# A change to a kernel

A Trainium2 kernel in raw Bass. Each change is traced through the code before it is run; then its result is given, and at the end why.

## The inputs

From the reference program:

~~~python
kernel_name = 'mk_decoder_postln_d1_seqx_r8_9a57c4'
~~~

The reference program's inputs, by name, type and shape:

~~~text
x: float32 [2, 256, 512]
ctx_4096: float32 [2, 512, 512]
L0_attn_ln_w: float32 [512]
L0_attn_ln_b: float32 [512]
L0_attn_Wq: float32 [512, 512]
L0_attn_Wk: float32 [128, 512]
L0_attn_Wv: float32 [128, 512]
L0_attn_Wo: float32 [512, 512]
L0_xattn_x1_scale: float32 [1]
L0_xattn_x1_zp: float32 [1]
L0_xattn_x2_scale: float32 [1]
L0_xattn_x2_zp: float32 [1]
L0_ffn_gate_qweight: int32 [64, 1376]
L0_ffn_gate_scales: float32 [4, 1376]
L0_ffn_gate_qzeros: int32 [4, 172]
L0_ffn_gate_g_idx: int32 [512]
L0_ffn_up_qweight: int32 [64, 1376]
L0_ffn_up_scales: float32 [4, 1376]
L0_ffn_up_qzeros: int32 [4, 172]
L0_ffn_up_g_idx: int32 [512]
L0_ffn_down_qweight: int32 [172, 512]
L0_ffn_down_scales: float32 [10, 512]
L0_ffn_down_qzeros: int32 [10, 64]
L0_ffn_down_g_idx: int32 [1376]
~~~

## The kernel

This version passes the check below. Parts that the changes do not touch are left out, as marked.

~~~python
from contextlib import ExitStack
import concourse.bass as bass
from concourse import mybir
F32, BF16, FP16, I32 = mybir.dt.float32, mybir.dt.bfloat16, mybir.dt.float16, mybir.dt.int32
ALU, ACT, AX = mybir.AluOpType, mybir.ActivationFunctionType, mybir.AxisListType
P = 128
B, S, D = 2, 256, 512
TILES = B * S // P
TPB = S // P
DC = D // P
HEADS, KV, DH = 32, 8, 16
REP = HEADS // KV
QKC = (HEADS + KV) * DH // P
WQ, WK, WV = 0, HEADS * DH, (HEADS + KV) * DH
WALL = (HEADS + 2 * KV) * DH
HALF = P // 2
QKW = P + HALF
SET = 8
SETS = HEADS // SET
PAIRS = SET // 2
KROWS = 4 * DH + 2
INTER = 1376
FC = -(-INTER // P)
GU, GD = D // P, INTER // P
MAGIC = 12582912.0
QB = 127.0
LN_EPS = 1e-5
ACT_MIN = 1e-5
PIECES = [(0, 512), (512, 512), (1024, INTER - 1024)]
def fwidth(j):
    return min(P, INTER - j * P)
def down_rows(j):
    if j < 8:
        return j, 8
    if j < 10:
        return 1024 + (j - 8), 2
    return 1280, 1
def gather_units():
    return [("gu", (m, c, p)) for p in range(len(PIECES)) for m in (1, 0) for c in range(DC)] + \
           [("down", j) for j in range(FC)]
def post_steps(b):
    return [(k, b) for k in ("attn_max", "attn_round", "attn_T", "attn_proj", "attn_ln", "ln_round", "ln_T",
                             "ctx_mm", "ctx_ln", "x2_T")]
SLOTS = B * SETS * PAIRS
MAX_LEAD = 8
SPLIT_END_AT = 4
CTX_REST_AT = 12
GU_SLOTS = 16
POST_FIRST, POST_END = 2, 8
DOWN_FIRST = 4
FFN_FIRST, FFN_EARLY = 8, 8
FILL = (1, 1, 0, 2, 1, 1, 1, 1, 1, 2)
DOWN_EARLY = 1
DOWN_CUTS = [(0, 4), (4, 8), (8, FC)]
def spread(steps, first, last):
    return [(first + n * (last - first) // len(steps), step) for n, step in enumerate(steps)]
def make_plan():
    ctx = [("ctx_op", (b, part, k)) for b in range(B) for part in range(2) for k in range(4)]
    plan = [("const", 0), ("wsum", 0), ("ln1_stats", 0), ("ln1", 0), ("xqT", 0), ("xqT", 1), ("ln1_stats", 1),
            ("wscale", 0), ("ln1", 1)] + ctx[:3] + [("xqT", 2)] + ctx[3:4] + [("xqT", 3)] + ctx[4:10] + \
# ... lines 61 to 74 left out
    def max_steps(first, last):
        out = []
        for kind, (s, q, pair) in maxima[first:last]:
            out.append((kind, (s, q, pair)))
            if (q, pair) == (0, 0) and s >= 1:
                out.append(("maxT", s - 1))
            if pair == PAIRS - 1:
                out.append(("max_end", (s, q)))
        if first < len(maxima) <= last:
            out.append(("maxT", B * SETS - 1))
        return out
    extra = {z: [] for z in range(SLOTS + 1)}
    gather = gather_units()
    gu, down = gather[:6 * 4], gather[6 * 4:]
# ... lines 89 to 92 left out
    ffn = [("ffn", (0, j)) for j in range(FC)]
    for z, step in spread(ffn[:FFN_EARLY], half + FFN_FIRST, SLOTS):
        extra[z].append(step)
    ffn = ffn[FFN_EARLY:]
# ... lines 97 to 114 left out
            plan += ms[:1] + st + e[:1] + ms[1:] + values + e[1:]
        if z in (8, 9):
            plan += [("ctx_sum", z - 8)]
    plan += [("pv", SLOTS // 2 - 1), ("norm", B * SETS - 1)]
    post = post_steps(1)
    fill = ffn[:]
    for u in range(TPB):
# ... lines 122 to 130 left out
    return split_units(plan)
def split_units(plan):
    out, late = [], []
    for step in plan:
# ... lines 135 to 146 left out
def decoder_layer(nc, x, ctx, wT, woT, ln_w, ln_b, qscal, gidx, sc_all, zq_all, qg, qu, qd, cst, shifts, out):
    plan = make_plan()
    with ExitStack() as stack:
        def sb(name, shape, dt):
            return stack.enter_context(nc.sbuf_tensor(name, shape, dt))
        def sem(name):
            return stack.enter_context(nc.semaphore(name))
# ... lines 154 to 157 left out
        region_a = sb("region_a", [P, FC * 2 * S], F32)
        w_raw = region_a[:, 0:DC * WALL].rearrange("p (c n) -> p c n", c=DC)
        wo_raw = region_a[:, DC * WALL:DC * (WALL + D)].rearrange("p (c n) -> p c n", c=DC)
        s_f32 = region_a[:, 0:INTER]
        s_rest = region_a[:, INTER:2 * INTER]
        s_part = region_a[:, 2 * INTER:2 * INTER + INTER // 2].bitcast(BF16)
        hT = region_a[:, 0:FC * S].rearrange("p (j t) -> p j t", j=FC)
        tern = sb("tern", [P, DC * (QKC * QKW + P)], BF16)
        w_qk = tern[:, 0:DC * QKC * QKW].rearrange("p (k n) -> p k n", n=QKW)
        w_v = tern[:, DC * QKC * QKW:DC * (QKC * QKW + P)].rearrange("p (c n) -> p c n", c=DC)
# ... lines 168 to 171 left out
        w_f32 = region_a[:, FC * 2 * S - 2 * D - 128:FC * 2 * S - 128].rearrange("p (a n) -> p a n", a=2)
        w_down = [region_a[:, FC * S + j * D:FC * S + (j + 1) * D] for j in range(DOWN_EARLY)] + \
# ... lines 174 to 200 left out
        ident = sb("ident", [P, P], F32)
# ... lines 202 to 208 left out
        small = sb("small", [P, 64], F32)
# ... lines 210 to 218 left out
        gate_act = trig
        rowcode = probs_flat[:, 2 * D:2 * D + 3 * P].rearrange("p (m r) -> p m r", m=3)
        zq = probs_flat[:, 2 * D + 3 * P:2 * D + 3 * P + INTER // 8].bitcast(I32)
        ones = probs_flat[:, 2 * D - P:2 * D]
        diag = probs_flat[:, 0:TILES * P].rearrange("p (u t) -> p u t", u=TILES)
        w_abs = probs_flat[:, DC * D:2 * DC * D].rearrange("p (c n) -> p c n", c=DC)
        def w_halves(m, c, piece):
            n0, nn = PIECES[piece]
            both = w_gu[:, m, c, n0:n0 + nn].bitcast(FP16)
            return both[:, 0:nn], both[:, nn:2 * nn]
        def tmp16(u):
            return tmp[:, u, 0, 0:D // 2].bitcast(BF16)
        magic = small[:, 0:1]
        half_neg = small[:, 1:2]
# ... lines 233 to 240 left out
        off1, off2, ss = small[:, 26:27], small[:, 27:28], small[:, 28:29]
        ss_off1, ss_off2, ss_off12 = small[:, 29:30], small[:, 30:31], small[:, 31:32]
        r_term = small[:, 32:36]
        s_max, s_top = small[:, 41:42], small[:, 42:43]
        s_bits = small[:, 43:46].bitcast(I32)
        power = small[:, 46:48]
        row_power, gate_half, gate_up_half = small[:, 48:49], small[:, 49:50], small[:, 50:51]
        is_gu = small[:, 52:54]
        st_bank = stack.enter_context(nc.psum_tensor("st_bank", [P, 4, 512], F32))
        dve_bank = [stack.enter_context(nc.psum_tensor(f"dve_bank{i}", [P, 512], F32)) for i in range(2)]
        pv_bank = stack.enter_context(nc.psum_tensor("pv_bank", [P, 512], F32))
        act_bank = stack.enter_context(nc.psum_tensor("act_bank", [P, 512], F32))
# ... lines 253 to 259 left out
        bank_full, bank_free = sem("bank_full"), sem("bank_free")
# ... lines 261 to 276 left out
        high_w, low_w = sem("high_w"), sem("low_w")
        smax_ready, power_ready, x2_halved, x2_split = sem("smax_ready"), sem("power_ready"), sem("x2_halved"), sem("x2_split")
        s_powered = sem("s_powered")
        onehotT_ready, srows_ready = sem("onehotT_ready"), sem("srows_ready")
        x1_ready, x1_scaled, x1_rounded, x1_cast = sem("x1_ready"), sem("x1_scaled"), sem("x1_rounded"), sem("x1_cast")
        x2_ready = sem("x2_ready")
        tanh_ready, h_ready = sem("tanh_ready"), sem("h_ready")
        turned_ready, high_ready = sem("turned_ready"), sem("high_ready")
        s_split, s_rest_ready = sem("s_split"), sem("s_rest_ready")
        z_ints_ready, z_ready = sem("z_ints_ready"), sem("z_ready")
        unpacked, nib_ready = sem("unpacked"), sem("nib_ready")
# ... lines 288 to 290 left out
        scratch = nc.dram_tensor("qk_scratch", [B, QKC, 2, P, S], FP16, kind="Internal").ap()
        units = gather_units()
        qk_steps = [i for kind, i in plan if kind == "qk"]
        st_items, n = {}, 0
        for kind, i in plan:
# ... lines 296 to 299 left out
        for kind, i in plan:
# ... lines 301 to 307 left out
        def wait_taken(eng, item):
            eng.wait_ge(pair_free[item % 2], item // 2 + 1)
        def wait_exp(eng, n, part):
            wait_taken(eng, st_items["st", (n, part)])
# ... lines 312 to 314 left out
        for kind, i in plan:
# ... lines 316 to 319 left out
        def unit_size(unit):
            kind, i = unit
            return (P, PIECES[i[2]][1]) if kind == "gu" else (fwidth(i), D)
        class Ring:
            def __init__(self, slots):
                self.n, self.slots = 0, slots
            def fill(self, eng, free):
                if self.n >= self.slots:
                    eng.wait_ge(free, self.n - self.slots + 1)
                self.n += 1
                return (self.n - 1) % self.slots
            def take(self, eng, full):
                self.n += 1
                eng.wait_ge(full, self.n)
                return (self.n - 1) % self.slots
        class Pairs:
            def __init__(self):
                self.n = 0
            def fill(self, pe):
                if self.n >= 2:
                    pe.wait_ge(pair_free[self.n % 2], self.n // 2)
                self.n += 1
                return (self.n - 1) % 2
            def take(self, eng=None):
                self.n += 1
                if eng is not None:
                    eng.wait_ge(pair_full, self.n)
                return (self.n - 1) % 2
# ... lines 348 to 410 left out
        def _(pe):
            ring, aring, pairs = Ring(2), Ring(1), Pairs()
            rows = [0]
            def transpose_rows(k, t=None):
                if t is None:
                    rows[0] += 1
                    pe.wait_ge(rowq_ready, rows[0])
                else:
                    pe.wait_ge(x1_cast, t + 1)
                aring.fill(pe, abank_done)
                dst = act_bank[:, 0:D // 2].bitcast(BF16)
                src = tmp16(k)
                for c in range(DC):
                    last = pe.transpose(dst[:, c * P:(c + 1) * P], src[:, c * P:(c + 1) * P], ident16[:, :])
                last.then_inc(abank_full, 1)
            for kind, i in plan:
# ... lines 427 to 457 left out
                if kind == "scale_power" and i == 1:
                    pe.wait_ge(smax_ready, 1)
                    k = ring.fill(pe, bank_free)
                    pe.matmul(dve_bank[k][0:1, 0:2 * GU], s_max[0:2 * GU, :], ident[0:2 * GU, 0:2 * GU],
                              start=True, stop=True).then_inc(bank_full, 1)
                if kind == "scale_power" and i == 2:
                    pe.wait_ge(smax_ready, 2)
                    k = ring.fill(pe, bank_free)
                    pe.matmul(dve_bank[k][:, 0:2], ones[0:1, :], s_bits[0:1, 1:3].bitcast(F32),
                              start=True, stop=True).then_inc(bank_full, 1)
                if kind == "ctx_sum":
                    pe.wait_ge(ctx_ready, 2 * (i + 1))
# ... lines 470 to 482 left out
                if kind == "max":
                    s, q, pair = i
                    b, h0 = s // SETS, SET * (s % SETS)
                    if q == 0 and pair == 0 and s % SETS < 2:
                        pe.wait_ge(stack_ready[b][s % SETS], 16 * (8 if s % SETS == 0 else 4))
                    k = ring.fill(pe, bank_free)
                    for e in range(2):
# ... lines 490 to 596 left out
                if kind == "ffn":
# ... lines 598 to 600 left out
                    if j % 4 == 0:
                        pe.wait_ge(low_w, 2 * DC * (j // 4 + 1))
                    if j == 0:
                        pe.wait_ge(x2_split, TPB * (b + 1))
# ... lines 605 to 615 left out
                if kind == "down_mm":
                    b, u, cut = i
                    j0, j1 = DOWN_CUTS[cut]
                    if u == 0:
                        pe.wait_ge(h_ready, FC * b + j1)
                        if b == 0:
                            for j in range(j0, j1):
                                wait_taken(pe, st_items["down", j])
                    if cut == 0 and b == 0:
                        if u == 0:
                            pe.wait_ge(oT_ready, B * SETS)
                        else:
                            pe.wait_ge(down_free, u)
                    if cut == 0 and b > 0:
                        down_k = ring.fill(pe, bank_free)
                    bank = dve_bank[down_k] if b > 0 else pv_bank
                    for j in range(j0, j1):
                        w = fwidth(j)
                        last = pe.matmul(bank[:, :], hT[0:w, j, u * P:(u + 1) * P], w_down[j][0:w, :],
                                         start=(j == 0), stop=(j == FC - 1))
                    if j1 == FC:
                        last.then_inc(bank_full if b > 0 else down_full, 1)
        @block.scalar
        def _(act):
            aring, pairs = Ring(1), Pairs()
            rows_scaled = [0]
            def scale_rows(src):
                for u in range(TPB):
                    rows_scaled[0] += 1
                    act.wait_ge(norm_ready, rows_scaled[0])
                    act.activation(tmp[:, u, 1, :], src(u), ACT.Copy, scale=amax[:, u, 2:3]).then_inc(scaled_ready, 1)
            def evacuate_rows(t):
                aring.take(act, abank_full)
                act.activation(rowT[:, :, t * P:(t + 1) * P],
                               act_bank[:, 0:D // 2].bitcast(BF16).rearrange("p (c t) -> p c t", c=DC),
                               ACT.Copy).then_inc(abank_done, 1)
            def cast(n):
                kk, nn = unit_size(units[n])
                act.wait_ge(unpacked, n + 1)
                if n >= 2:
                    wait_taken(act, st_items[units[n - 2]])
                act.activation(nib16[0:kk, n % 2, 0:nn], nibbles[0:kk, n % 2, 0:nn], ACT.Copy).then_inc(nib_ready, 1)
            for j in range(SET):
                act.dma_start(trig[j::SET, :, :].rearrange("d a t -> d (a t)"), cst[0:DH, P:P + 2 * S]).then_inc(in_trig, 16)
            for kind, i in plan:
                if kind == "wsum":
# ... lines 662 to 668 left out
                if kind == "wscale":
# ... lines 670 to 674 left out
                    act.activation(turned[:, :, QKC - 1, :, :], raw[:, :, QKC - 1, :, :], ACT.Copy, scale=wscale[:, 1:2])
                    act.activation(w_raw[:, :, WV:WALL], w_raw[:, :, WV:WALL], ACT.Copy, scale=wscale[:, 2:3]).then_inc(w_scaled, 1)
                    act.activation(wo_raw, wo_raw, ACT.Copy, scale=wscale[:, 3:4]).then_inc(w_scaled, 1)
                if kind == "xqT":
                    evacuate_rows(i)
                if kind == "qk":
                    b, c = i
                    n = qk_steps.index(i)
                    act.wait_ge(turned_ready, n + 1)
                    act.activation(qk_halves[b][:, c, 0, :], tmp[:, n % 2, 1, 0:S], ACT.Copy).then_inc(high_ready, 1)
                if kind == "v":
                    aring.take(act, abank_full)
# ... lines 687 to 706 left out
                if kind == "onehots":
                    n0, n1 = 8 * i, min(19, 8 * i + 8)
                    aring.take(act, abank_full)
                    act.activation(onehot[:, n0:n1, :],
                                   act_bank[:, :].bitcast(BF16).rearrange("p (k r) -> p k r", r=P)[:, 0:n1 - n0, :],
                                   ACT.Copy).then_inc(abank_done, 1)
                if kind == "split":
                    act.wait_ge(in_sc, 32)
                    act.wait_ge(power_ready, 1)
                    act.activation(s_f32[0:96, :], s_f32[0:96, :], ACT.Copy, scale=row_power[0:96, :]).then_inc(s_powered, 1)
                    act.wait_ge(s_powered, 1)
                    act.activation(s_rows[0:32, :], s_f32[0:32, :], ACT.Copy).then_inc(s_split, 1)
                    act.activation(s_part[0:96, :], s_f32[0:96, :], ACT.Copy).then_inc(s_split, 1)
                if kind == "split_end":
                    act.wait_ge(s_rest_ready, 1)
                    act.activation(s_rows[32:64, :], s_rest[32:64, :], ACT.Copy).then_inc(s_split, 1)
                    act.activation(s_part[64:96, :], s_rest[64:96, :], ACT.Copy).then_inc(s_split, 1)
                    cast(0)
                if kind == "pre":
# ... lines 726 to 728 left out
                    if n >= 2:
                        wait_taken(act, st_items[units[n - 2]])
                    act.activation(nib16[0:kk, n % 2, 0:nn], st_bank[0:kk, 2 * a, 0:nn], ACT.Copy).then_inc(centred_ready, 1)
                    if n + 1 < len(units):
                        cast(n + 1)
                    if n >= 1 and units[n - 1][0] == "gu":
                        wait_taken(act, st_items[units[n - 1]])
                        act.activation(w_halves(*units[n - 1][1])[0], w_f32[:, (n - 1) % 2, 0:unit_size(units[n - 1])[1]],
                                       ACT.Copy).then_inc(high_w, 1)
                if kind == "maxT":
                    s = i
                    aring.take(act, abank_full)
                    if s >= 2:
                        act.wait_ge(m_stacked[s % 2], 32 * (s // 2))
                    act.activation(maxT[:, s % 2, :], act_bank[0:2 * SET, 0:S // 2].bitcast(FP16), ACT.Copy).then_inc(abank_done, 1)
                if kind == "st":
                    n, part = i
# ... lines 746 to 751 left out
                if kind == "pv" and i % TPB == TPB - 1:
                    s = i // TPB
                    act.wait_ge(probs_used, i + 1)
                    if s >= 2:
                        act.wait_ge(attn_ready, s - 1)
                    act.activation(oT[:, s % 2, :], pv_bank[:, :], ACT.Copy).then_inc(oT_ready, 1)
                if kind == "attn_max":
                    scale_rows(lambda u: attn[:, u, :])
# ... lines 760 to 774 left out
                if kind == "x2_T":
                    for u in range(TPB):
                        t = TPB * i + u
                        aring.take(act, abank_full)
                        act.activation(tmp[:, u, 0, :], act_bank[:, :], ACT.Copy).then_inc(abank_done, 1)
                    for u in range(TPB):
                        t = TPB * i + u
                        act.wait_ge(abank_done, taken["x2_T", i, u])
                        act.activation(x2_high[:, :, t * P:(t + 1) * P], tmp[:, u, 0, :].rearrange("p (c t) -> p c t", c=DC),
                                       ACT.Copy).then_inc(x2_halved, 1)
                if kind == "ffn":
                    b, j = i
                    n = b * FC + j
                    w = fwidth(j)
                    act.wait_ge(bank_full, ffn_items[i] + 1)
                    if n >= 2:
                        act.wait_ge(h_ready, n - 1)
                    act.activation(gate_act[0:w, n % 2, :], dve_bank[ffn_items[i] % 2][0:w, 0:S], ACT.Tanh,
                                   scale=gate_half[0:w, :]).then_inc(tanh_ready, 1)
        @block.gpsimd
        def _(pool):
            n = 0
            steps = [0]
            def done(ins):
                steps[0] += 1
                ins.then_inc(pool_step, 1)
                pool.wait_ge(pool_step, steps[0])
            done(pool.memset(v_rows[:, :, :, :], 0.0))
            pool.memset(v_rows[:, :, :, DH:DH + 1], 1.0).then_inc(v_cleared, 1)
            pool.wait_ge(v_cleared, 1)
            pool.memset(qk_stack[4 * DH:KROWS, :, HEADS:, :], -1.0).then_inc(rows_cleared, 1)
            pool.wait_ge(rows_cleared, 1)
            pool.wait_ge(const_ready, 1)
            for kind, i in plan:
                if kind in ("ln1_stats", "attn_proj", "ctx_mm", "down_out"):
                    for t in [TPB * i[0] + i[1]] if kind == "down_out" else range(TPB * i, TPB * i + TPB):
                        n += 1
                        pool.wait_ge(var_ready, n)
                        pool.tensor_tensor(rstd[:, t:t + 1], mv[:, t, 2:3], half_neg, ALU.pow).then_inc(rstd_ready, 1)
                        pool.wait_ge(rstd_ready, n)
                if kind == "pre" and units.index(i) >= 1 and units[units.index(i) - 1][0] == "gu":
                    k = units.index(i) - 1
                    high, low = w_halves(*units[k][1])
                    pool.wait_ge(high_w, k + 1)
                    pool.tensor_tensor(low, w_f32[:, k % 2, 0:unit_size(units[k])[1]], high, ALU.subtract).then_inc(low_w, 1)
                    pool.wait_ge(low_w, k + 1)
                if kind == "indices":
                    pool.wait_ge(in_s, 80)
                    f = gixf
                    done(pool.tensor_copy(f[:, 0, :], gix[:, :]))
                    gu_cols, d_cols = slice(0, 2 * DC), slice(2 * DC, 19)
                    for cols, g in ((gu_cols, GU), (d_cols, GD)):
                        done(pool.tensor_scalar(f[:, 1, cols], f[:, 0, cols], 0.0, float(g), ALU.is_lt, ALU.mult))
                    done(pool.tensor_tensor(f[:, 2, :], f[:, 0, :], f[:, 1, :], ALU.add))
                    for cols, g in ((gu_cols, GU), (d_cols, GD)):
                        done(pool.tensor_scalar(f[:, 0, cols], f[:, 2, cols], 0.0, float(g - 1), ALU.max, ALU.min))
                    for k in range(19):
                        done(pool.tensor_scalar(onehotT[:, k, :], rowcode[:, 0 if k < DC else 1 if k < 2 * DC else 2, :],
                                                f[:, 0, k:k + 1], None, ALU.is_equal))
                    pool.sem_inc(onehotT_ready, 1)
                    done(pool.memset(s_rows[96:P, :].bitcast(F32), 0.0))
                    done(pool.memset(z_rows[0:96, :].bitcast(F32), 0.0))
                if kind == "split":
                    pool.wait_ge(s_split, 2)
                    pool.tensor_tensor(s_rest[0:96, :], s_f32[0:96, :], s_part[0:96, :], ALU.subtract).then_inc(s_rest_ready, 1)
                    pool.wait_ge(s_rest_ready, 1)
                if kind == "ints":
                    pool.wait_ge(z_ints_ready, 1)
                    z = z_int[96:P, :, :]
                    for dst, src in ((z_rows[96:P, 0:1024].rearrange("p (v i) -> p v i", v=8), z[:, :, 0:128]),
                                     (z_rows[96:P, 1024:1280].rearrange("p (c i r) -> p r c i", c=2, r=4),
                                      z[:, :, 128:160].rearrange("p (r c) i -> p r c i", c=2)),
                                     (z_rows[96:P, 1280:INTER].rearrange("p (i v) -> p v i", v=8), z[:, :, 160:172])):
                        done(pool.tensor_scalar(dst, src, -1.0, -1.0, ALU.mult, ALU.add))
                    pool.sem_inc(z_ready, 1)
                if kind == "split_end":
                    pool.wait_ge(s_split, 4)
                    pool.tensor_tensor(s_rows[64:96, :], s_rest[64:96, :], s_part[64:96, :], ALU.subtract).then_inc(srows_ready, 1)
                    pool.wait_ge(srows_ready, 1)
        @block.vector
        def _(dve):
            ring = Ring(2)
            steps, lns, scaled = [0], [0], [0]
            def link(*instructions):
                for ins in instructions:
                    steps[0] += 1
                    ins.then_inc(dve_step, 1)
                dve.wait_ge(dve_step, steps[0])
            def statistics(tiles):
                link(*[dve.bn_stats(stats[:, t, 0:6], state[:, t, :]) for t in tiles])
                link(*[dve.bn_aggr(mv[:, t, 0:2], stats[:, t, 0:6]) for t in tiles])
                for t in tiles:
                    dve.tensor_scalar(mv[:, t, 2:3], mv[:, t, 1:2], LN_EPS, None, ALU.add).then_inc(var_ready, 1)
                lns[0] += len(tiles)
            def normalise(tiles):
                dve.wait_ge(rstd_ready, lns[0])
                link(*[dve.tensor_scalar(state[:, t, :], state[:, t, :], mv[:, t, 0:1], rstd[:, t:t + 1],
                                         ALU.subtract, ALU.mult) for t in tiles])
# ... lines 873 to 886 left out
            def quantise_rows(tiles, src):
                link(*[dve.tensor_reduce(amax[:, u, 0:1], src(u), AX.X, ALU.max, apply_absolute_value=True) for u in range(TPB)])
                link(*[dve.tensor_scalar(row_s[:, t, 0:1], amax[:, u, 0:1], ACT_MIN, 1.0 / QB, ALU.max, ALU.mult)
                       for u, t in enumerate(tiles)])
            for kind, i in plan:
# ... lines 892 to 961 left out
                if kind in ("qk", "qk_end"):
# ... lines 963 to 971 left out
                    if n >= 1:
                        b, c = qk_steps[n - 1]
                        dve.wait_ge(high_ready, n)
                        dve.tensor_tensor(qk_halves[b][:, c, 1, :], tmp[:, (n - 1) % 2, 1, 0:S], qk_halves[b][:, c, 0, :],
                                          ALU.subtract).then_inc(halves_ready, 1)
                    if kind == "qk":
                        dve.wait_ge(bank_free, ring.n)
                        if n >= 2:
                            dve.wait_ge(halves_ready, n - 1)
                        dve.tensor_tensor(tmp[:, n % 2, 1, 0:S], rot[:, 0:S], rot[:, S:2 * S], ALU.add).then_inc(turned_ready, 1)
                if kind == "scale_power" and i == 0:
                    dve.wait_ge(in_sc, 32)
                    dve.tensor_reduce(s_max[0:2 * GU, :], s_f32[0:2 * GU, :], AX.X, ALU.max,
                                      apply_absolute_value=True).then_inc(smax_ready, 1)
                if kind == "scale_power" and i == 1:
                    k = ring.take(dve, bank_full)
                    dve.tensor_reduce(s_top[0:1, :], dve_bank[k][0:1, 0:2 * GU], AX.X, ALU.max).then_inc(bank_free, 1)
                    dve.wait_ge(bank_free, ring.n)
                    link(dve.tensor_scalar(s_top[0:1, :], s_top[0:1, :], 2.0 ** -50, None, ALU.max))
                    link(dve.tensor_scalar(s_bits[0:1, 0:1], s_top[0:1, :].bitcast(I32), 23, None, ALU.logical_shift_right))
                    link(dve.tensor_scalar(s_bits[0:1, 1:2], s_bits[0:1, 0:1], -1, 262, ALU.mult, ALU.add),
                         dve.tensor_scalar(s_bits[0:1, 2:3], s_bits[0:1, 0:1], -8, None, ALU.add))
                    dve.tensor_scalar(s_bits[0:1, 1:3], s_bits[0:1, 1:3], 23, None, ALU.logical_shift_left).then_inc(smax_ready, 1)
                if kind == "scale_power" and i == 2:
                    k = ring.take(dve, bank_full)
                    dve.tensor_copy(power, dve_bank[k][:, 0:2]).then_inc(bank_free, 1)
                    dve.wait_ge(bank_free, ring.n)
                    dve.scalar_tensor_tensor(out=row_power, in0=is_gu[:, 0:1], scalar=power[:, 0:1], in1=is_gu[:, 1:2],
                                             op0=ALU.mult, op1=ALU.add).then_inc(power_ready, 1)
                    link(dve.tensor_scalar(gate_half, power[:, 1:2], 0.5, None, ALU.mult))
                    link(dve.tensor_tensor(gate_up_half, gate_half, power[:, 1:2], ALU.mult))
                if kind == "ctx_sum":
                    b = i
                    if b == 0:
                        dve.wait_ge(halves_ready, len(qk_steps))
                    k = ring.take(dve, bank_full)
                    dve.tensor_scalar(corr[:, b, :], dve_bank[k][:, :], ss_off1, ss_off12, ALU.mult, ALU.add).then_inc(bank_free, 1)
                if kind == "ints":
                    dve.wait_ge(in_sc, 32)
# ... lines 1011 to 1021 left out
                if kind == "max":
                    s, q, pair = i
                    k = ring.take(dve, bank_full)
                    dve.tensor_reduce(mrow[:, q, 0, 2 * pair:2 * pair + 2],
                                      dve_bank[k][:, :].rearrange("p (e k) -> p e k", e=2), AX.X, ALU.max).then_inc(bank_free, 1)
                if kind == "max_end":
                    s, q = i
# ... lines 1029 to 1031 left out
                    link(dve.tensor_tensor(mhalf[:, q, 0, :], mrow[:, q, 0, :], mrow[:, q, 0, :], ALU.max))
                    dve.tensor_tensor(mhalf[:, q, 1, :], mrow[:, q, 0, :], mhalf[:, q, 0, :], ALU.subtract).then_inc(m_ready, 1)
                    dve.wait_ge(m_ready, TPB * s + q + 1)
                if kind in ("gu", "down"):
                    n = units.index((kind, i))
                    kk, nn = unit_size(units[n])
                    if i == (0, 0, 0):
                        dve.wait_ge(ctx_ready, 2 * B)
                    dst = w_f32[:, n % 2, 0:nn] if kind == "gu" else w_down[i][0:kk, :]
                    if kind == "down" and i == DOWN_EARLY:
                        wait_exp(dve, SLOTS // 2 // B - 1, 0)
                        wait_exp(dve, SLOTS // 2 // B - 1, 1)
                    item = st_items[kind, i]
                    a = item % 2
                    dve.wait_ge(centred_ready, n + 1)
                    if kind == "gu" and n >= 2:
                        dve.wait_ge(low_w, n - 1)
                    dve.tensor_tensor(dst, nib16[0:kk, n % 2, 0:nn], st_bank[0:kk, 2 * a + 1, 0:nn],
                                      ALU.mult).then_inc(pair_free[a], 1)
# ... lines 1051 to 1095 left out
                if kind == "ctx_mm":
# ... lines 1097 to 1101 left out
                    for t in tiles:
                        k = ring.take(dve, bank_full)
                        dve.scalar_tensor_tensor(out=state[:, t, :], in0=dve_bank[k][:, :], scalar=ss, in1=state[:, t, :],
                                                 op0=ALU.mult, op1=ALU.add).then_inc(bank_free, 1)
                    dve.wait_ge(bank_free, ring.n)
                    statistics(tiles)
# ... lines 1108 to 1111 left out
                if kind == "x2_T":
                    for u in range(TPB):
                        t = TPB * i + u
                        dve.wait_ge(x2_halved, t + 1)
                        dve.tensor_tensor(x2_low[:, :, t * P:(t + 1) * P], tmp[:, u, 0, :].rearrange("p (c t) -> p c t", c=DC),
                                          x2_high[:, :, t * P:(t + 1) * P], ALU.subtract).then_inc(x2_split, 1)
                if kind == "ffn":
                    b, j = i
# ... lines 1120 to 1122 left out
                    dve.wait_ge(tanh_ready, n + 1)
                    g = gate_act[0:w, n % 2, :]
                    link(dve.scalar_tensor_tensor(out=g, in0=g, scalar=1.0, in1=dve_bank[k][0:w, 0:S], op0=ALU.add, op1=ALU.mult))
                    link(dve.scalar_tensor_tensor(out=hT[0:w, j, :], in0=g, scalar=gate_up_half[0:w, :], in1=dve_bank[k][0:w, S:2 * S],
                                                  op0=ALU.mult, op1=ALU.mult))
                    dve.sem_inc(h_ready, 1)
                    dve.sem_inc(bank_free, 1)
                if kind == "down_out":
# ... lines 1131 to 1135 left out
                    else:
                        src, freed = dve_bank[ring.take(dve, bank_full)], bank_free
                    row = state[:, t, :].rearrange("p (i v) -> p v i", v=8)
                    dve.tensor_tensor(row, row, src[:, :].rearrange("p (v i) -> p v i", v=8), ALU.add).then_inc(freed, 1)
                    dve.wait_ge(freed, u + 1 if b == 0 else ring.n)
                    statistics([t])
                    normalise([t])
                    dve.sem_inc(out_ready, 1)
def kernel(**inputs):
# ... lines 1145 to 1148 left out
    def pack(m):
        return np.ascontiguousarray(m.reshape(-1, P, m.shape[1]).transpose(1, 0, 2))
# ... lines 1151 to 1178 left out
        row = part % 32 - r0
# ... lines 1180 to 1206 left out
    args = [nc.dram_tensor(n, v.shape, mybir.dt.from_np(v.dtype), kind="ExternalInput").ap() for n, v in arrays.items()]
    out = nc.dram_tensor("out", (B, S, D), F32, kind="ExternalOutput").ap()
# ... lines 1209 to 1212 left out
~~~

## The check

Each version is built for the chip and then run in the instruction-level simulator with its race detector on. The run must end, and the outputs must be finite and agree with the reference within bounds. A version can fail by a data race, a semaphore race, a deadlock, NaN or inf, wrong values, a read of memory that it has not written, or a refusal by the build. The simulator fills memory that was never written with NaN and refuses most reads of bytes that still belong to an earlier tile.

## Change 1, to the kernel above

~~~diff
--- before.py
+++ after.py
@@ -23,6 +23,7 @@
 FC = -(-INTER // P)
 GU, GD = D // P, INTER // P
 MAGIC = 12582912.0
+H_DOWN, H_UP = 2.0 ** -29, 2.0 ** 29
 QB = 127.0
 LN_EPS = 1e-5
 ACT_MIN = 1e-5
@@ -115,7 +116,7 @@
             plan += ms[:1] + st + e[:1] + ms[1:] + values + e[1:]
         if z in (8, 9):
             plan += [("ctx_sum", z - 8)]
-    plan += [("pv", SLOTS // 2 - 1), ("norm", B * SETS - 1)]
+    plan += [("pv", SLOTS // 2 - 1), ("norm", B * SETS - 1), ("last_high", 0)]
     post = post_steps(1)
     fill = ffn[:]
     for u in range(TPB):
@@ -161,7 +162,8 @@
         s_f32 = region_a[:, 0:INTER]
         s_rest = region_a[:, INTER:2 * INTER]
         s_part = region_a[:, 2 * INTER:2 * INTER + INTER // 2].bitcast(BF16)
-        hT = region_a[:, 0:FC * S].rearrange("p (j t) -> p j t", j=FC)
+        h_high, h_low = (region_a[:, n * FC * S // 2:(n + 1) * FC * S // 2].bitcast(FP16).rearrange("p (j t) -> p j t", j=FC)
+                         for n in range(2))
         tern = sb("tern", [P, DC * (QKC * QKW + P)], BF16)
         w_qk = tern[:, 0:DC * QKC * QKW].rearrange("p (k n) -> p k n", n=QKW)
         w_v = tern[:, DC * QKC * QKW:DC * (QKC * QKW + P)].rearrange("p (c n) -> p c n", c=DC)
@@ -226,6 +228,11 @@
             n0, nn = PIECES[piece]
             both = w_gu[:, m, c, n0:n0 + nn].bitcast(FP16)
             return both[:, 0:nn], both[:, nn:2 * nn]
+        def down_halves(j):
+            both = w_down[j][0:fwidth(j), :].bitcast(FP16)
+            return both[:, 0:D], both[:, D:2 * D]
+        def unit_halves(unit):
+            return w_halves(*unit[1]) if unit[0] == "gu" else down_halves(unit[1])
         def tmp16(u):
             return tmp[:, u, 0, 0:D // 2].bitcast(BF16)
         magic = small[:, 0:1]
@@ -241,10 +248,11 @@
         off1, off2, ss = small[:, 26:27], small[:, 27:28], small[:, 28:29]
         ss_off1, ss_off2, ss_off12 = small[:, 29:30], small[:, 30:31], small[:, 31:32]
         r_term = small[:, 32:36]
-        s_max, s_top = small[:, 41:42], small[:, 42:43]
-        s_bits = small[:, 43:46].bitcast(I32)
-        power = small[:, 46:48]
-        row_power, gate_half, gate_up_half = small[:, 48:49], small[:, 49:50], small[:, 50:51]
+        s_max, s_top = small[:, 41:42], small[:, 42:44]
+        s_bits = small[:, 44:50].bitcast(I32)
+        power = small[:, 54:58]
+        row_power, gate_half, out_scale = small[:, 58:59], small[:, 59:60], small[:, 60:61]
+        down_power = small[:, 61:62]
         is_gu = small[:, 52:54]
         st_bank = stack.enter_context(nc.psum_tensor("st_bank", [P, 4, 512], F32))
         dve_bank = [stack.enter_context(nc.psum_tensor(f"dve_bank{i}", [P, 512], F32)) for i in range(2)]
@@ -281,6 +289,7 @@
         x1_ready, x1_scaled, x1_rounded, x1_cast = sem("x1_ready"), sem("x1_scaled"), sem("x1_rounded"), sem("x1_cast")
         x2_ready = sem("x2_ready")
         tanh_ready, h_ready = sem("tanh_ready"), sem("h_ready")
+        h_halved, h_split = sem("h_halved"), sem("h_split")
         turned_ready, high_ready = sem("turned_ready"), sem("high_ready")
         s_split, s_rest_ready = sem("s_split"), sem("s_rest_ready")
         z_ints_ready, z_ready = sem("z_ints_ready"), sem("z_ready")
@@ -458,12 +467,13 @@
                 if kind == "scale_power" and i == 1:
                     pe.wait_ge(smax_ready, 1)
                     k = ring.fill(pe, bank_free)
-                    pe.matmul(dve_bank[k][0:1, 0:2 * GU], s_max[0:2 * GU, :], ident[0:2 * GU, 0:2 * GU],
+                    groups = 2 * GU + GD
+                    pe.matmul(dve_bank[k][0:1, 0:groups], s_max[0:groups, :], ident[0:groups, 0:groups],
                               start=True, stop=True).then_inc(bank_full, 1)
                 if kind == "scale_power" and i == 2:
                     pe.wait_ge(smax_ready, 2)
                     k = ring.fill(pe, bank_free)
-                    pe.matmul(dve_bank[k][:, 0:2], ones[0:1, :], s_bits[0:1, 1:3].bitcast(F32),
+                    pe.matmul(dve_bank[k][:, 0:4], ones[0:1, :], s_bits[0:1, 2:6].bitcast(F32),
                               start=True, stop=True).then_inc(bank_full, 1)
                 if kind == "ctx_sum":
                     pe.wait_ge(ctx_ready, 2 * (i + 1))
@@ -617,10 +627,9 @@
                     b, u, cut = i
                     j0, j1 = DOWN_CUTS[cut]
                     if u == 0:
-                        pe.wait_ge(h_ready, FC * b + j1)
+                        pe.wait_ge(h_split, FC * b + j1)
                         if b == 0:
-                            for j in range(j0, j1):
-                                wait_taken(pe, st_items["down", j])
+                            pe.wait_ge(low_w, len(units) - FC + j1)
                     if cut == 0 and b == 0:
                         if u == 0:
                             pe.wait_ge(oT_ready, B * SETS)
@@ -631,8 +640,11 @@
                     bank = dve_bank[down_k] if b > 0 else pv_bank
                     for j in range(j0, j1):
                         w = fwidth(j)
-                        last = pe.matmul(bank[:, :], hT[0:w, j, u * P:(u + 1) * P], w_down[j][0:w, :],
-                                         start=(j == 0), stop=(j == FC - 1))
+                        tokens = slice(u * P, (u + 1) * P)
+                        high, low = down_halves(j)
+                        for n, (lhs, rhs) in enumerate(((h_high, high), (h_high, low), (h_low, high))):
+                            last = pe.matmul(bank[:, :], lhs[0:w, j, tokens], rhs,
+                                             start=(j == 0 and n == 0), stop=(j == FC - 1 and n == 2))
                     if j1 == FC:
                         last.then_inc(bank_full if b > 0 else down_full, 1)
         @block.scalar
@@ -655,6 +667,13 @@
                 if n >= 2:
                     wait_taken(act, st_items[units[n - 2]])
                 act.activation(nib16[0:kk, n % 2, 0:nn], nibbles[0:kk, n % 2, 0:nn], ACT.Copy).then_inc(nib_ready, 1)
+            def high_part(n):
+                kk, nn = unit_size(units[n])
+                wait_taken(act, st_items[units[n]])
+                if units[n] == ("down", DOWN_EARLY):
+                    wait_exp(act, SLOTS // 2 // B - 1, 0)
+                    wait_exp(act, SLOTS // 2 // B - 1, 1)
+                act.activation(unit_halves(units[n])[0], w_f32[0:kk, n % 2, 0:nn], ACT.Copy).then_inc(high_w, 1)
             for j in range(SET):
                 act.dma_start(trig[j::SET, :, :].rearrange("d a t -> d (a t)"), cst[0:DH, P:P + 2 * S]).then_inc(in_trig, 16)
             for kind, i in plan:
@@ -731,10 +750,10 @@
                     act.activation(nib16[0:kk, n % 2, 0:nn], st_bank[0:kk, 2 * a, 0:nn], ACT.Copy).then_inc(centred_ready, 1)
                     if n + 1 < len(units):
                         cast(n + 1)
-                    if n >= 1 and units[n - 1][0] == "gu":
-                        wait_taken(act, st_items[units[n - 1]])
-                        act.activation(w_halves(*units[n - 1][1])[0], w_f32[:, (n - 1) % 2, 0:unit_size(units[n - 1])[1]],
-                                       ACT.Copy).then_inc(high_w, 1)
+                    if n >= 1:
+                        high_part(n - 1)
+                if kind == "last_high":
+                    high_part(len(units) - 1)
                 if kind == "maxT":
                     s = i
                     aring.take(act, abank_full)
@@ -788,9 +807,11 @@
                     w = fwidth(j)
                     act.wait_ge(bank_full, ffn_items[i] + 1)
                     if n >= 2:
-                        act.wait_ge(h_ready, n - 1)
+                        act.wait_ge(h_split, n - 1)
                     act.activation(gate_act[0:w, n % 2, :], dve_bank[ffn_items[i] % 2][0:w, 0:S], ACT.Tanh,
                                    scale=gate_half[0:w, :]).then_inc(tanh_ready, 1)
+                    act.wait_ge(h_ready, n + 1)
+                    act.activation(h_high[0:w, j, :], gate_act[0:w, n % 2, :], ACT.Copy).then_inc(h_halved, 1)
         @block.gpsimd
         def _(pool):
             n = 0
@@ -799,6 +820,12 @@
                 steps[0] += 1
                 ins.then_inc(pool_step, 1)
                 pool.wait_ge(pool_step, steps[0])
+            def low_part(n):
+                kk, nn = unit_size(units[n])
+                high, low = unit_halves(units[n])
+                pool.wait_ge(high_w, n + 1)
+                pool.tensor_tensor(low, w_f32[0:kk, n % 2, 0:nn], high, ALU.subtract).then_inc(low_w, 1)
+                pool.wait_ge(low_w, n + 1)
             done(pool.memset(v_rows[:, :, :, :], 0.0))
             pool.memset(v_rows[:, :, :, DH:DH + 1], 1.0).then_inc(v_cleared, 1)
             pool.wait_ge(v_cleared, 1)
@@ -812,12 +839,16 @@
                         pool.wait_ge(var_ready, n)
                         pool.tensor_tensor(rstd[:, t:t + 1], mv[:, t, 2:3], half_neg, ALU.pow).then_inc(rstd_ready, 1)
                         pool.wait_ge(rstd_ready, n)
-                if kind == "pre" and units.index(i) >= 1 and units[units.index(i) - 1][0] == "gu":
-                    k = units.index(i) - 1
-                    high, low = w_halves(*units[k][1])
-                    pool.wait_ge(high_w, k + 1)
-                    pool.tensor_tensor(low, w_f32[:, k % 2, 0:unit_size(units[k])[1]], high, ALU.subtract).then_inc(low_w, 1)
-                    pool.wait_ge(low_w, k + 1)
+                if kind == "pre" and units.index(i) >= 1:
+                    low_part(units.index(i) - 1)
+                if kind == "last_high":
+                    low_part(len(units) - 1)
+                if kind == "ffn":
+                    b, j = i
+                    k, w = b * FC + j, fwidth(j)
+                    pool.wait_ge(h_halved, k + 1)
+                    pool.tensor_tensor(h_low[0:w, j, :], gate_act[0:w, k % 2, :], h_high[0:w, j, :], ALU.subtract).then_inc(h_split, 1)
+                    pool.wait_ge(h_split, k + 1)
                 if kind == "indices":
                     pool.wait_ge(in_s, 80)
                     f = gixf
@@ -981,25 +1012,29 @@
                         dve.tensor_tensor(tmp[:, n % 2, 1, 0:S], rot[:, 0:S], rot[:, S:2 * S], ALU.add).then_inc(turned_ready, 1)
                 if kind == "scale_power" and i == 0:
                     dve.wait_ge(in_sc, 32)
-                    dve.tensor_reduce(s_max[0:2 * GU, :], s_f32[0:2 * GU, :], AX.X, ALU.max,
+                    dve.tensor_reduce(s_max[0:2 * GU + GD, :], s_f32[0:2 * GU + GD, :], AX.X, ALU.max,
                                       apply_absolute_value=True).then_inc(smax_ready, 1)
                 if kind == "scale_power" and i == 1:
                     k = ring.take(dve, bank_full)
-                    dve.tensor_reduce(s_top[0:1, :], dve_bank[k][0:1, 0:2 * GU], AX.X, ALU.max).then_inc(bank_free, 1)
+                    link(dve.tensor_reduce(s_top[0:1, 0:1], dve_bank[k][0:1, 0:2 * GU], AX.X, ALU.max))
+                    dve.tensor_reduce(s_top[0:1, 1:2], dve_bank[k][0:1, 2 * GU:2 * GU + GD], AX.X, ALU.max).then_inc(bank_free, 1)
                     dve.wait_ge(bank_free, ring.n)
                     link(dve.tensor_scalar(s_top[0:1, :], s_top[0:1, :], 2.0 ** -50, None, ALU.max))
-                    link(dve.tensor_scalar(s_bits[0:1, 0:1], s_top[0:1, :].bitcast(I32), 23, None, ALU.logical_shift_right))
-                    link(dve.tensor_scalar(s_bits[0:1, 1:2], s_bits[0:1, 0:1], -1, 262, ALU.mult, ALU.add),
-                         dve.tensor_scalar(s_bits[0:1, 2:3], s_bits[0:1, 0:1], -8, None, ALU.add))
-                    dve.tensor_scalar(s_bits[0:1, 1:3], s_bits[0:1, 1:3], 23, None, ALU.logical_shift_left).then_inc(smax_ready, 1)
+                    link(dve.tensor_scalar(s_bits[0:1, 0:2], s_top[0:1, :].bitcast(I32), 23, None, ALU.logical_shift_right))
+                    link(dve.tensor_scalar(s_bits[0:1, 2:4], s_bits[0:1, 0:2], -1, 262, ALU.mult, ALU.add),
+                         dve.tensor_scalar(s_bits[0:1, 4:6], s_bits[0:1, 0:2], -8, None, ALU.add))
+                    dve.tensor_scalar(s_bits[0:1, 2:6], s_bits[0:1, 2:6], 23, None, ALU.logical_shift_left).then_inc(smax_ready, 1)
                 if kind == "scale_power" and i == 2:
                     k = ring.take(dve, bank_full)
-                    dve.tensor_copy(power, dve_bank[k][:, 0:2]).then_inc(bank_free, 1)
+                    dve.tensor_copy(power, dve_bank[k][:, 0:4]).then_inc(bank_free, 1)
                     dve.wait_ge(bank_free, ring.n)
-                    dve.scalar_tensor_tensor(out=row_power, in0=is_gu[:, 0:1], scalar=power[:, 0:1], in1=is_gu[:, 1:2],
+                    link(dve.tensor_tensor(down_power, is_gu[:, 1:2], power[:, 1:2], ALU.mult))
+                    dve.scalar_tensor_tensor(out=row_power, in0=is_gu[:, 0:1], scalar=power[:, 0:1], in1=down_power,
                                              op0=ALU.mult, op1=ALU.add).then_inc(power_ready, 1)
-                    link(dve.tensor_scalar(gate_half, power[:, 1:2], 0.5, None, ALU.mult))
-                    link(dve.tensor_tensor(gate_up_half, gate_half, power[:, 1:2], ALU.mult))
+                    link(dve.tensor_scalar(gate_half, power[:, 2:3], 0.5, None, ALU.mult),
+                         dve.scalar_tensor_tensor(out=out_scale, in0=power[:, 2:3], scalar=H_UP, in1=power[:, 2:3],
+                                                  op0=ALU.mult, op1=ALU.mult))
+                    link(dve.tensor_tensor(out_scale, out_scale, power[:, 3:4], ALU.mult))
                 if kind == "ctx_sum":
                     b = i
                     if b == 0:
@@ -1037,14 +1072,11 @@
                     kk, nn = unit_size(units[n])
                     if i == (0, 0, 0):
                         dve.wait_ge(ctx_ready, 2 * B)
-                    dst = w_f32[:, n % 2, 0:nn] if kind == "gu" else w_down[i][0:kk, :]
-                    if kind == "down" and i == DOWN_EARLY:
-                        wait_exp(dve, SLOTS // 2 // B - 1, 0)
-                        wait_exp(dve, SLOTS // 2 // B - 1, 1)
+                    dst = w_f32[0:kk, n % 2, 0:nn]
                     item = st_items[kind, i]
                     a = item % 2
                     dve.wait_ge(centred_ready, n + 1)
-                    if kind == "gu" and n >= 2:
+                    if n >= 2:
                         dve.wait_ge(low_w, n - 1)
                     dve.tensor_tensor(dst, nib16[0:kk, n % 2, 0:nn], st_bank[0:kk, 2 * a + 1, 0:nn],
                                       ALU.mult).then_inc(pair_free[a], 1)
@@ -1123,7 +1155,7 @@
                     dve.wait_ge(tanh_ready, n + 1)
                     g = gate_act[0:w, n % 2, :]
                     link(dve.scalar_tensor_tensor(out=g, in0=g, scalar=1.0, in1=dve_bank[k][0:w, 0:S], op0=ALU.add, op1=ALU.mult))
-                    link(dve.scalar_tensor_tensor(out=hT[0:w, j, :], in0=g, scalar=gate_up_half[0:w, :], in1=dve_bank[k][0:w, S:2 * S],
+                    link(dve.scalar_tensor_tensor(out=g, in0=g, scalar=0.5 * H_DOWN, in1=dve_bank[k][0:w, S:2 * S],
                                                   op0=ALU.mult, op1=ALU.mult))
                     dve.sem_inc(h_ready, 1)
                     dve.sem_inc(bank_free, 1)
@@ -1136,7 +1168,8 @@
                     else:
                         src, freed = dve_bank[ring.take(dve, bank_full)], bank_free
                     row = state[:, t, :].rearrange("p (i v) -> p v i", v=8)
-                    dve.tensor_tensor(row, row, src[:, :].rearrange("p (v i) -> p v i", v=8), ALU.add).then_inc(freed, 1)
+                    dve.scalar_tensor_tensor(out=row, in0=src[:, :].rearrange("p (v i) -> p v i", v=8), scalar=out_scale, in1=row,
+                                             op0=ALU.mult, op1=ALU.add).then_inc(freed, 1)
                     dve.wait_ge(freed, u + 1 if b == 0 else ring.n)
                     statistics([t])
                     normalise([t])
~~~

### Trace

1. Hunks in order.
 - Constants `H_DOWN`, `H_UP`. The plan gains `("last_high", 0)` after the last `norm`.
 - `hT` becomes FP16 `h_high`, `h_low` in the same columns of `region_a`. `down_halves` and `unit_halves` view `w_down[j]` as two FP16 halves.
 - `small`: `s_top` 42:44, `s_bits` 44:50, `power` 54:58, `row_power` 58, `gate_half` 59, `out_scale` 60, `down_power` 61. New semaphores `h_halved`, `h_split`.
 - PE: `scale_power` over 18 rows and 4 results; `down_mm` waits on `h_split` and `low_w` and runs three matmuls per j.
 - ACT: `high_part` for all units, plus `h_high`. Pool: `low_part`, `h_low`.
 - DVE: power maths, down units into `w_f32`, h in place in `gate_act`, `out_scale` in `down_out`.

2. Layout. FC = 11, S = 256, so `region_a` has 5632 columns. `h_high` takes 0:1408 and `h_low` 1408:2816, together exactly the old `hT`. `w_down[0]` is 2816:3328 and `w_f32` 4480:5504, so neither overlaps h. Each `w_down` half is D FP16 values, 512 + 512 in 512 F32 words. The last unit has fwidth(10) = 96 rows, and `w_f32[0:kk, ...]`, `high` and `low` all use 96.

3. Columns of `small`. `is_gu` stays at 52:54, between `s_bits` (ends at 50) and `power` (starts at 54). The printed names do not collide. Some names are set in lines left out; a clash there cannot be checked.

4. Scale maths. GU = 4 and GD = 10 give 18 rows, which `s_max[0:18]` writes and PE reads after `smax_ready` 1. The bank gets columns 0:18. DVE reduces 0:8, linked, then 8:18. `s_bits` 0:2 hold exponents e, 2:4 hold 262-e, 4:6 hold e-8; the shift covers 2:6, and PE sends 2:6, so `power` is (2^(135-e) for gu, same for down, 2^(e-135) for gu, same for down). The clamp at 2^-50 makes e at least 77, so 262-e is at most 185, a valid exponent. Every read of the four is after a link or a wait. Do rows 8 to 17 hold the down scales? The packing is left out; the old code already scaled `s_f32[0:96, :]` with `is_gu` telling two kinds of row apart, which fits.

5. Is the algebra equal? The gate bank G' = G/p2, and U' = U/p2. The buffer holds (1+tanh)·G'·U'·0.5·2^-29. The real h is that times p2·p2·2^29, and the down bank must also be multiplied by p3. `out_scale` is p2·H_UP·p2, then times `power[:, 3:4]`. These agree, and `row_power` picks power 0 for gu rows and `down_power` for the others.

6. FP16 range. Scales end below 512, so a weight is at most about 16·512 = 8192, well below 65504. A sum over 512 terms with x2 of order one gives about 2^15 per gate or up value; the product near 2^30 times 2^-29 is of order 2, with tails of hundreds. This does not depend on the size of the input scales, because the power normalises them. High plus low keeps about 22 bits. The dropped low·low term is negligible.

7. `w_f32` reuse. DVE unit n writes slot n % 2 after `low_w >= n - 1`, which means lows 0 to n-2 are done. For n = 24 (the first down), `low_w >= 23` means unit 22, the last user of slot 0. Pool's low follows `high_w >= n + 1`, so ACT's read is covered too. The last, n = 34, needs 33. ACT reads after `wait_taken` of the same unit, and DVE increments `pair_free` on that write. Ordered.

8. Does ACT's new wait for unit n-1 inside `pre` n close a cycle? `cast(n + 1)`, run just before, already waits for `st_items[units[n - 1]]`. So `high_part(n - 1)` adds no later dependency. DVE unit n needs the low of n-2, made at `pre` n-1, earlier in the plan. `last_high` takes n = 34 after every attention slot, and DVE work there does not wait on it. No cycle appears; `split_units` is partly left out.

9. The removed `wait_exp` pair on DVE moves to ACT in `high_part` for `("down", 1)`, before ACT's first write into that storage. n = SLOTS // 2 // B - 1 = 7, the last `st` of batch 0. Does ACT wait for its own future exp? Down units come in the second half of the slots by `DOWN_FIRST`, though the placing lines are left out; DVE's earlier wait fits the same order. Later down writes follow on ACT, and Pool follows through `high_w`. Older PE readers of the storage are covered by the moved `wait_exp` pair.

10. The h path, n = 0: ACT tanh, DVE two linked ops in place, `h_ready` 1, ACT `h_high`, `h_halved` 1, Pool `h_low`, `h_split` 1. For n = 2, ACT reuses `gate_act` slot 0 after `h_split >= 1`: Pool has finished unit 0, and ACT's copy and DVE's ops precede it. At n = 21, it waits for 20, unit 19. ACT now blocks on `h_ready` inside its step, but DVE's matching step depends only on the tanh already issued. Pool touches SBUF only, so its operands are in a memory that it can access.

11. Batch 1 rewrites h while PE may read batch 0's. ACT's write follows `bank_full` for that `ffn`, which PE raises after its earlier matmuls; the Trainium skill's TensorE page says matmuls start and complete in program order. Columns of one j stay the same j's, up to the high and low halves, and the PE order is decided by plan lines left out. Old `s_f32` and `s_rest` bytes were read before `srows_ready`, far earlier.

12. `down_mm`: cut ends 4, 8, 11 need `h_split` 4, 8, 11 and `low_w` 28, 32, 35. Could the wait for 35 precede `last_high` in the plan? Batch 0's cut 0 waits for `oT_ready` 8, raised at pv 15, and `last_high` follows that directly before the final fill loop, so PE's wait is met. The start flag is only on j = 0, n = 0 and stop only on j = 10, n = 2, so one group per bank; the PSUM page of the Trainium skill says matmuls without the first flag accumulate where the bit is set.

13. `down_out`: one PSUM input, `out_scale` a per-partition scalar written and linked on DVE long before, the same interleaved view for `row`, and elementwise in place. Legal and correctly permuted.

14. Weighing: no fault follows from the printed lines. The riskiest new access is ACT and Pool writing the FP16 halves of `w_down`, closed by `wait_taken`, the moved `wait_exp` and `low_w` at `down_mm`. What remains is hidden: overlays of `w_f32` and `small`, and the exact plan. The forecast is a pass.

Verdict before the run: it passes the check (chance of passing: 77 in 100).

### Result

The version passed the check.

## Why change 1 passed

A near version deadlocked:

~~~text
DeadlockException: Deadlock detected!
simulate(): machine quiescent with 19 timeline(s) still parked — deadlock:
  core 0 I-1422: parked on SemWait { wait: SyncWait { sync_type: semaphore, id: 172, ant_name: Some("h_split"), wait_mode: sem_ge_imm, wait_value: Some(11), wait_reg: None }, receive_overhead_ns: 12 }
  core 0 I-147: parked on SemWait { wait: SyncWait { sync_type: semaphore, id: 184, ant_name: Some("out_ready"), wait_mode: sem_ge_imm, wait_value: Some(1), wait_reg: None }, receive_overhead_ns: 0 }
[cut]
~~~

From that version to this one:

~~~diff
--- before.py
+++ after.py
@@ -846,9 +846,8 @@
                 if kind == "ffn":
                     b, j = i
-                    n = b * FC + j
-                    w = fwidth(j)
-                    pool.wait_ge(h_halved, n + 1)
-                    pool.tensor_tensor(h_low[0:w, j, :], gate_act[0:w, n % 2, :], h_high[0:w, j, :], ALU.subtract).then_inc(h_split, 1)
-                    pool.wait_ge(h_split, n + 1)
+                    k, w = b * FC + j, fwidth(j)
+                    pool.wait_ge(h_halved, k + 1)
+                    pool.tensor_tensor(h_low[0:w, j, :], gate_act[0:w, k % 2, :], h_high[0:w, j, :], ALU.subtract).then_inc(h_split, 1)
+                    pool.wait_ge(h_split, k + 1)
                 if kind == "indices":
                     pool.wait_ge(in_s, 80)
~~~

Pool's block keeps a running count, `n = 0` then `n += 1` in the statistics branch, and uses it in `pool.wait_ge(var_ready, n)`. The new `ffn` branch sits in the same loop and function. It is safe here because it names its index `k` (`k, w = b * FC + j, fwidth(j)`), so `n` survives; `low_part(n)` has its own parameter.

The near version wrote `n = b * FC + j` there. Before `attn_proj` of batch 1 the true count is 8: four tiles from `ln1_stats`, two from `attn_proj`, two from `ctx_mm`. If `ffn` (0, 9) comes just before it, `n` becomes 9, and the first tile takes `n` = 10 instead of 9. DVE raises `var_ready` to 10, so Pool passes that wait, but its write of `rstd` brings `rstd_ready` only to 9, and Pool parks at its own `pool.wait_ge(rstd_ready, n)` for 10. DVE's `normalise` waits for the same 10. Pool then never makes the low part of `ffn` (0, 10), so `h_split` stops short of the 11 wanted by PE's `pe.wait_ge(h_split, FC * b + j1)`, the wait in the message; `out_ready` 1 fails downstream.

The clobber is in the code. The exact interleaving is likely: the plan lines are left out and the message is cut before Pool's wait. The deciding rule is Python's, from the code: an assignment in a function replaces the name's value on later trips of its loop too, until the name is assigned again.

On a chip. No chip run of this version is shown, and a pass in the simulator leaves that open.

The trace in hindsight. The forecast was right. Steps 7, 8, 10 and 12 carried it: slot reuse, waits and the split-h chain, with recounts that hold (24 `gu` units, 35 in all, `low_w` 28, 32, 35; `oT_ready` 8 at pv 15). Step 8 overstates one point: at the last `pre`, n = 34, `if n + 1 < len(units)` skips the cast, so `high_part(33)` does add a wait there, for unit 33; that unit's DVE write needs `centred_ready` 34 and `low_w` 32, both from earlier steps, so its conclusion stands. Step 10 followed `h_halved` to `h_split` but did not look at the neighbouring Pool branch that carries `n`, so the place where the near version broke was never examined. Steps 3, 4, 8, 9 and 11 rested partly on left-out lines: hidden `small` columns, scale packing, `split_units`, placing of down units, PE order. The pass settles those doubts for the simulator on this input.

To carry over. When a branch is added to an engine's loop over the plan, check every name it assigns against counters that other branches of that function carry between trips, above all those used as semaphore targets.
